# A change to a kernel

A Trainium2 kernel in raw Bass. Each change is traced through the code before it is run; then its result is given, and at the end why.

## The inputs

From the reference program:

~~~python
kernel_name = 'mk_seq_postln_d1_jaxref_r8_f9eae1'
_drawn_inputs = setup_inputs
def setup_inputs(seed: int=0):
    np.random.seed(seed)
    _w = jnp.asarray
    def _L0_attn_setup():
        import jax, jax.numpy as jnp
        import numpy as np
        import math
        B, S, HID = (2, 500, 128)
        H, W, STRIDE = (16, 64, 32)
        D = HID // H
        key = jax.random.key(seed)
        ks = jax.random.split(key, 10)
        std = 0.02
        inp = {'hidden_states': jax.random.normal(ks[0], (B, S, HID), dtype=jnp.float32), 'Wq': jax.random.normal(ks[1], (HID, HID), dtype=jnp.float32) * std, 'bq': jnp.zeros((HID,), dtype=jnp.float32), 'Wk': jax.random.normal(ks[2], (HID, HID), dtype=jnp.float32) * std, 'bk': jnp.zeros((HID,), dtype=jnp.float32), 'Wv': jax.random.normal(ks[3], (HID, HID), dtype=jnp.float32) * std, 'bv': jnp.zeros((HID,), dtype=jnp.float32), 'Wo': jax.random.normal(ks[4], (HID, HID), dtype=jnp.float32) * std, 'bo': jnp.zeros((HID,), dtype=jnp.float32), 'pos_bias': jax.random.normal(ks[5], (H, W, W), dtype=jnp.float32) * std}
        return inp
    _L0_attn_in = _L0_attn_setup()
    def _L0_ffn_setup():
        import jax, jax.numpy as jnp
        import numpy as np
        TOP_K = 2
        key = jax.random.key(seed)
        k0, k1, k2, k3, k4 = jax.random.split(key, 5)
        B, S, D, H, E = (4, 256, 128, 256, 8)
        x = jax.random.normal(k0, (B, S, D), dtype=jnp.float32)
        router_w = jax.random.normal(k1, (E, D), dtype=jnp.float32) * D ** (-0.5)
        w_gate = jax.random.normal(k2, (E, D, H), dtype=jnp.float32) * D ** (-0.5)
        w_up = jax.random.normal(k3, (E, D, H), dtype=jnp.float32) * D ** (-0.5)
        w_down = jax.random.normal(k4, (E, H, D), dtype=jnp.float32) * H ** (-0.5)
        return {'x': x, 'router_w': router_w, 'w_gate': w_gate, 'w_up': w_up, 'w_down': w_down}
    _L0_ffn_in = _L0_ffn_setup()
    _d = {'L0_attn_hidden_states': _L0_attn_in['hidden_states'], 'L0_attn_Wq': _L0_attn_in['Wq'], 'L0_attn_bq': _L0_attn_in['bq'], 'L0_attn_Wk': _L0_attn_in['Wk'], 'L0_attn_bk': _L0_attn_in['bk'], 'L0_attn_Wv': _L0_attn_in['Wv'], 'L0_attn_bv': _L0_attn_in['bv'], 'L0_attn_Wo': _L0_attn_in['Wo'], 'L0_attn_bo': _L0_attn_in['bo'], 'L0_attn_pos_bias': _L0_attn_in['pos_bias'], 'L0_ffn_router_w': _L0_ffn_in['router_w'], 'L0_ffn_w_gate': _L0_ffn_in['w_gate'], 'L0_ffn_w_up': _L0_ffn_in['w_up'], 'L0_ffn_w_down': _L0_ffn_in['w_down']}
    _x0 = _d['L0_attn_hidden_states']
    _d['L0_attn_hidden_states'] = jax.random.normal(jax.random.fold_in(jax.random.key(seed), 1), (32, 256, 128), dtype=_x0.dtype)
    del _x0
    return _d
def setup_inputs(seed=0):
    import zlib
    import numpy as np
    out = dict(_drawn_inputs(seed))
    spreads = {'L0_attn_bq': (0.0, 0.8),
     'L0_attn_bk': (0.0, 2.0),
     'L0_attn_bv': (0.0, 0.1),
     'L0_attn_bo': (0.0, 0.1)}
    factors = {'L0_attn_Wq': 7.716, 'L0_attn_Wk': 7.525, 'L0_attn_pos_bias': 26.638}
    for name, (base, spread) in spreads.items():
        noise = np.random.default_rng([zlib.crc32(name.encode()), seed]).standard_normal(out[name].shape)
        drawn = base * np.exp(spread * noise) if base else spread * noise
        out[name] = jnp.asarray(drawn.astype(out[name].dtype))
    for name, factor in factors.items():
        out[name] = (out[name] * factor).astype(out[name].dtype)
    return out
~~~

## The kernel

This version passes the check below. Parts that the changes do not touch are left out, as marked.

~~~python
from contextlib import ExitStack
import math
import concourse.bass as bass
from concourse import mybir
F32 = mybir.dt.float32
F32R = mybir.dt.float32r
F16 = mybir.dt.float16
BF16 = mybir.dt.bfloat16
U32 = mybir.dt.uint32
I32 = mybir.dt.int32
ALU = mybir.AluOpType
ACT = mybir.ActivationFunctionType
AX_X = mybir.AxisListType.X
P = 128
B, S, DM = 32, 256, 128
H, W, STRIDE = 16, 64, 32
D = DM // H
E, HID = 8, 256
WIDE = DM + E
EPS = 1e-5
EULER = 2.718281828459045
SCALE = 1.0 / float(D) ** 0.5
STEPS = B // 2
TOK = 2 * S
TT = TOK // P
CHUNKS = B * S // TOK
HALF = 256
HT = HALF // P
N_TOK = B * S
TOP = 2
ROW = DM + 2
PARTS = N_TOK // HALF
REGION = N_TOK + HALF
FULL = TOP * N_TOK // HALF
SPARE = E - 1
SLOT_CHUNKS = FULL + SPARE
KNOWN = STEPS - 4
FIRST = ((KNOWN + 1) * TOP * TOK - E * (HALF - 1) + HALF - 1) // HALF
REST = SLOT_CHUNKS - FIRST
AHEAD = CHUNKS
XBUF = 8
HBUF = 4
RBUF = 8
WBUF = 3
LATE = 2
G = 4
C = 4
BY_POOL = (4, 7, 10, 13)
UNITS = [(0, 64), (128, 192), (256, 320), (384, 448), (32, 96), (160, 416), (288, 352)]
NU = len(UNITS)
SHARES = [(1.0, 0.5), (0.5, 0.5), (0.5, 1.0 / 3.0), (2.0 / 3.0, 1.0)]
TURNS = NU + 2
def share(first_token):
    w = (first_token % S) // STRIDE
    return 0 if w == 0 else 3 if w == 6 else 2 if w == 5 else 1
def place(j, g):
    return 8 * (j // 2) + 2 * g + j % 2
def build(nc, x, wq, bq, wk, bk, wv, bv, wo, bo, bias, bias_t, rw_t, wg, wu, wd, out):
    scratch = nc.dram_tensor("scratch", (2, 2, 4, C, D * G, TOK), F16, kind="Internal").ap()
    slots = nc.dram_tensor("slots", (E * REGION + SPARE * HALF, ROW), F32, kind="Internal").ap()
    results = nc.dram_tensor("results", (TOP * N_TOK + (E + SPARE) * HALF, DM), F32, kind="Internal").ap()
    results_steps = results[0:TOP * N_TOK, :].rearrange("(i p t c) d -> i p (t c d)", t=TT, p=P, c=TOP)
    x_steps = x.rearrange("b s d -> (b s) d").rearrange("(i t p) d -> i p t d", t=TT, p=P)
    out_steps = out.rearrange("b s d -> (b s) d").rearrange("(i p t) d -> i p (t d)", t=TT, p=P)
    with ExitStack() as ctx:
        def sb(name, shape, dt=F32):
            return ctx.enter_context(nc.sbuf_tensor(name, shape, dt))
        def sem(name):
            return ctx.enter_context(nc.semaphore(name))
        both = ctx.enter_context(nc.psum_tensor("both", [P, 2, 512], F32))
        bank = [both[:, i, :] for i in range(2)]
        quarter_ps = both[:, :, :].rearrange("p b (h c) -> p (b h) c", h=2)
        score_ps = ctx.enter_context(nc.psum_tensor("score_ps", [P, 2, 512], F32))
        scoret_ps = ctx.enter_context(nc.psum_tensor("scoret_ps", [P, 2, 512], F32))
        o_ps = ctx.enter_context(nc.psum_tensor("o_ps", [P, 512], F32))
        ctx_ps = ctx.enter_context(nc.psum_tensor("ctx_ps", [P, 512], F32))
        ident = sb("ident", [P, P])
        fold_f = sb("fold_f", [P, P])
        fold = sb("fold", [P, P], F16)
        half = sb("half", [P, P], BF16)
        diag = sb("diag", [P, 2, 4, 64])
        minus_half = sb("minus_half", [P, TT])
        w_q, w_k = (sb(n, [P, P]) for n in ("w_q", "w_k"))
        w_v, w_o = (sb(n, [P, WIDE]) for n in ("w_v", "w_o"))
        b_oc = sb("b_oc", [P, 1])
        r_sums = sb("r_sums", [P, 2, E])
        b_q, b_k, b_v, b_qs = (sb(n, [P, 1]) for n in ("b_q", "b_k", "b_v", "b_qs"))
        b_o = sb("b_o", [P, P])
        bias_hl = sb("bias_hl", [P, 2, 1024], F16)
        wgu_sb = sb("wgu_sb", [P, E, 2, 2 * HID])
        wd_sb = sb("wd_sb", [P, E, 2, P])
        lane = sb("lane", [P, E])
        counts = sb("counts", [P, 2, E])
        rows_sb = sb("rows_sb", [P, 2, TOP, TT, ROW])
        slot_at = sb("slot_at", [P, 2, TOP * TT], U32)
        fill_at = sb("fill_at", [P, E], I32)
        result_at = [sb(f"result_at{n}", [P, HT], U32) for n in range(RBUF)]
        expert_at, first_at = sb("expert_at", [P, SLOT_CHUNKS], I32), sb("first_at", [P, SLOT_CHUNKS], I32)
        attention = ExitStack()
        def sb(name, shape, dt=F32):
            return attention.enter_context(nc.sbuf_tensor(name, shape, dt))
        x_sb = sb("x_sb", [P, 2, TT, P])
        xb_sb = sb("xb_sb", [P, 2, TT, P])
        xt_sb = sb("xt_sb", [P, 2, TOK])
        qk_f = sb("qk_f", [P, 2, TOK])
        qk_hl = sb("qk_hl", [P, 2, 2, TOK], F16)
        v_sb = sb("v_sb", [P, 2, NU, H, 2, D + 1])
        neg_max = sb("neg_max", [P, 2, 2, NU, H // 2])
        maxt_sb = sb("maxt_sb", [NU * H, P], BF16)
        max_rows = sb("max_rows", [P, NU * H // 2, 64], BF16)
        prob = sb("prob", [P, 2, 1024])
        recip = sb("recip", [P, 8, 2])
        o_sb = sb("o_sb", [P, 2, 2, 8, D])
        ctxt_sb = sb("ctxt_sb", [P, TOK])
        res = sb("res", [P, TT, P])
        stats = sb("stats", [P, TT, 6])
        mean_var = sb("mean_var", [P, TT, 2])
        ve = sb("ve", [P, TT])
        rstd = sb("rstd", [P, TT])
        shift1 = sb("shift1", [P, TT])
        tri = sb("tri", [P, P], BF16)
        ones = sb("ones", [P, P], BF16)
        euler = sb("euler", [P, TOP * TT])
        x_logit, sum_logit = sb("x_logit", [P, 2, TT, E]), sb("sum_logit", [P, TT, E])
        mean_logit = sb("mean_logit", [P, TT, E])
        logit, top = sb("logit", [P, TT, E]), sb("top", [P, TT, E])
        top_at = sb("top_at", [P, TT, E], U32)
# ... lines 128 to 142 left out
        blocks = products_in.enter_context(nc.sbuf_tensor("blocks", [P, 2, 2, G, 4, TOK], F16))
        stack = products_in.enter_context(nc.sbuf_tensor("stack", [P, 2, 2, G, TOK], F16))
# ... lines 145 to 154 left out
        fill = sb("fill", [P, E, HT, ROW])
        early, wide, turned = [0], [0], [0]
        qk_free = qk_f[:, :, :].rearrange("p n t -> p (n t)")
        hl_free = qk_hl[:, :, :, :].rearrange("p n h t -> p (n h t)").bitcast(F32)
        xt_free = xt_sb[:, 0, :]
        region, marks, upto, number = (reuse(qk_free, early, *n) for n in ((E,), (E, PARTS), (E, E), (FIRST, E)))
        taken, full, cum, jump, ahead, rem, rise = (reuse(qk_free, early, E) for _ in range(7))
        first_of = reuse(qk_free, early, E + 1)
        over, at_most, summed = (reuse(hl_free, wide, *n) for n in ((E, PARTS), (E, E), (E, E)))
        past = reuse(hl_free, wide, FIRST, E)
        jumps = reuse(xt_free, turned, FIRST, E)
        first_f, expert_k = (reuse(xt_free, turned, FIRST) for _ in range(2))
        expert_f, expert_of, used, unused, spare_at, spare_of, at_f = (reuse(hl_free, wide, REST) for _ in range(7))
        rows_made = sem("rows_made")
        chain, neg_done, expo_done = sem("chain"), sem("neg_done"), sem("expo_done")
        wo_ps1, wo_turned, sums_made, r_ps, r_ready = sem("wo_ps1"), sem("wo_turned"), sem("sums_made"), sem("r_ps"), sem("r_ready")
        rank_ps, scattered = sem("rank_ps"), [sem(f"scattered{n}") for n in range(2)]
        qk_in, bqk_in, consts_in = sem("qk_in"), sem("bqk_in"), sem("consts_in")
        ident_made, v_cleared = sem("ident_made"), sem("v_cleared")
        bias_in = sem("bias_in")
        made = sem("made")
        first_constants = sem("first_constants")
        constants = sem("constants")
        bqs_ready = sem("bqs_ready")
        dve_made = sem("dve_made")
        x_in = sem("x_in")
        xt_ps = sem("xt_ps")
        xt_ready = sem("xt_ready")
        qk_ps, qk_copied = sem("qk_ps"), sem("qk_copied")
        v_ps, v_copied = sem("v_ps"), sem("v_copied")
        halves = sem("halves")
        xb_ready = sem("xb_ready")
        scratched = sem("scratched")
        w_turned = sem("w_turned")
        s_stacked = sem("s_stacked")
        t_stacked = sem("t_stacked")
        cleared = sem("cleared")
        rows_cleared = sem("rows_cleared")
        s_ready, max_done = sem("s_ready"), sem("max_done")
        maxt_ps, maxt_ready, rows_in = sem("maxt_ps"), sem("maxt_ready"), sem("rows_in")
        st_ready, exp_done, pv_done = sem("st_ready"), sem("exp_done"), sem("pv_done")
        recip_done, norm_done = sem("recip_done"), sem("norm_done")
        ctx_done, ctxt_ready, wo_ps = sem("ctx_done"), sem("ctxt_ready"), sem("wo_ps")
        res_done, stats_done, mv_done = sem("res_done"), sem("stats_done"), sem("mv_done")
        ve_done, rstd_done, x1_done = sem("ve_done"), sem("rstd_done"), sem("x1_done")
        shift1_done = sem("shift1_done")
        w_in, rw_in = sem("w_in"), sem("rw_in")
        w_high, w_low, w_ready = sem("w_high"), sem("w_low"), sem("w_ready")
        load_in, xt2_ps = [sem(f"load_in{n}") for n in range(XBUF)], sem("xt2_ps")
        x_high, x_low = sem("x_high"), sem("x_low")
        tables, table_at, filled, made_tables = sem("tables"), sem("table_at"), sem("filled"), sem("made_tables")
# ... lines 206 to 214 left out
        N_QK, N_CONST = 2, 4
        LINKS = 16
        def after(eng, semaphore, count):
            if not isinstance(count, int) or count > 0:
                eng.wait_ge(semaphore, count)
        def settle(eng):
            eng.nop(nofuse=True)
        def there(k):
            return not isinstance(k, int) or k < STEPS
        def all_steps(eng, step):
            for i in range(STEPS):
                step(i, i % 2, i == 0, i == STEPS - 1)
        def scratch_free(eng, k):
            after(eng, s_stacked, 80 * (k - 1))
            settle(eng)
            after(eng, t_stacked, 80 * (k - 1))
            settle(eng)
        def store_half(eng, k, par, n, copies=range(C)):
            eng.wait_ge(halves, 4 * k + 2 * n + 2)
            eng.nop(nofuse=True)
            for c in copies:
                part = c % 2 if n == 0 else c // 2
                eng.dma_start(scratch[par, n, :, c, :, :].rearrange("j r t -> r j t"),
                              qk_hl[:, n, part, :]).then_inc(scratched, 16)
        def block_in(eng, par, n, j, signal):
            eng.dma_start(blocks[32 * j:32 * j + 32, par, 1 - n, :, j, :],
                          scratch[par, 1 - n, j].rearrange("c (d g) t -> (c d) g t", g=G)).then_inc(signal, 16)
# ... lines 242 to 246 left out
        def scatter(k, n):
            nc.gpsimd.indirect_dma_start(slots, bass.IndirectOffsetOnAxis(ap=slot_at[:, k % 2, n:n + 1], axis=0),
                                         rows_sb[:, k % 2, n // TT, n % TT, :], None).then_inc(scattered[k % 2], 16)
        def ranks_ps(k):
            return bank[1 if there(k + 2) else 0][:, HALF:2 * HALF]
        def residual_ps(k):
            if there(k + 1):
                return [(quarter_ps[:, :, 0:WIDE], 0, TT)]
            return [(bank[0][:, 0:3 * WIDE].rearrange("p (t c) -> p t c", c=WIDE), 0, 3),
                    (o_ps[:, HALF:HALF + WIDE].unsqueeze(1), 3, TT)]
        def table_value(eng, table, s, largest):
            return eng.value_load(table[0:1, s:s + 1], min_val=0, max_val=largest)
        def turned_scores(i, u):
            return scoret_ps if there(i + 1) or u % 2 == 0 else score_ps
        def turned_ps(s):
            return bank[1 if s < 2 * HT * HBUF or s % 2 else 0][:, 0:HALF]
        attention.close()
        def sb(name, shape, dt=F32):
            return ctx.enter_context(nc.sbuf_tensor(name, shape, dt))
        total_sb = sb("total_sb", [P, 4, TT, DM])
        stats2, mv2 = sb("stats2", [P, 2, TT, 6]), sb("mv2", [P, 4, TT, 2])
        ve2, rstd2, shift2 = sb("ve2", [P, TT]), sb("rstd2", [P, 4, TT]), sb("shift2", [P, 4, TT])
        y_sb = sb("y_sb", [P, 4, TT, DM])
        with nc.Block() as block:
            @block.sync
            def _(sp):
                def load(k, par):
                    after(sp, xt_ps, k)
                    settle(sp)
                    after(sp, xb_ready, k - 1)
                    settle(sp)
                    sp.dma_start(x_sb[:, par, :, :], x_steps[k]).then_inc(x_in, 16)
                load(0, 0)
                for n, src in enumerate((wq, wk)):
                    sp.dma_start(qk_f[:, n, 0:P], src).then_inc(qk_in, 16)
                for dst, src in ((b_q, bq), (b_k, bk)):
                    sp.dma_start(dst[:, :], src.rearrange("(j r a) -> r j a", j=4, a=1),
                                 allow_slow_non_contiguous=True).then_inc(bqk_in, 16)
                for dst, src in ((w_v, wv), (w_o, wo)):
                    sp.dma_start(dst[:, 0:DM], src).then_inc(consts_in, 16)
                sp.dma_start(b_v[:, :], bv.rearrange("(p a) -> p a", a=1)).then_inc(consts_in, 16)
                sp.dma_start(b_o[:, :], bo.rearrange("(a d) -> a d", a=1).to_broadcast([P, DM])).then_inc(consts_in, 16)
                sp.dma_start(w_v[:, DM:WIDE], rw_t).then_inc(rw_in, 16)
                sp.dma_start(b_oc[:, :], bo.rearrange("(p a) -> p a", a=1)).then_inc(rw_in, 16)
                for n, src in ((0, bias), (1, bias_t)):
                    for rows in (0, 64):
                        sp.dma_start(prob[rows:rows + 64, n, :], src).then_inc(bias_in, 16)
                def halves_out(k, par):
                    scratch_free(sp, k)
                    store_half(sp, k, par, 0)
                    store_half(sp, k, par, 1, range(2))
                def landed(k):
                    sp.wait_ge(scratched, 16 * 2 * C * (k + 1))
                    settle(sp)
                def stacks(k, par, n, signal, js=range(4)):
                    after(sp, signal, 80 * k)
                    settle(sp)
                    if isinstance(k, int) and k < 2:
                        sp.wait_ge(cleared, k + 1)
                        settle(sp)
                    sp.dma_start(stack[:, par, n, :, :],
                                 scratch[par, n].rearrange("j c (d g) t -> (j c d) g t", g=G)).then_inc(signal, 16)
                    for j in js:
                        block_in(sp, par, n, j, signal)
                def stacks_s(k, par):
                    after(sp, s_ready, NU * (k - 1))
                    settle(sp)
                    stacks(k, par, 0, s_stacked)
                def stacks_t(k, par):
                    after(sp, st_ready, NU * (k - 1))
                    settle(sp)
                    stacks(k, par, 1, t_stacked)
                def weights():
                    sp.dma_start(wgu_sb[:, :, 1, 0:HID], wg.rearrange("e d h -> d e h")).then_inc(w_in, 16)
                    sp.dma_start(wgu_sb[:, :, 1, HID:2 * HID], wu.rearrange("e d h -> d e h")).then_inc(w_in, 16)
                    sp.dma_start(wd_sb[:, :, :, :], wd.rearrange("e (n p) d -> p e n d", p=P)).then_inc(w_in, 16)
                def rows(k):
                    after(sp, st_ready, NU * k)
                    settle(sp)
                    sp.wait_ge(maxt_ready, k + 1)
                    settle(sp)
                    for a in range(2):
                        sp.dma_start(max_rows[a:a + 65:64, :, :], maxt_sb[:, 64 * a:64 * a + 64]).then_inc(rows_in, 16)
                def step(i, par, first, last):
                    if there(i + 1):
                        stacks_t(i + 1, 1 - par)
                    if there(i + 2):
                        halves_out(i + 2, par)
                    if there(i + 2):
                        landed(i + 2)
                        stacks_s(i + 2, par)
                    if there(i + 3):
                        load(i + 3, 1 - par)
                    if there(i + 1):
                        rows(i + 1)
                load(1, 1)
                store_half(sp, 0, 0, 0)
                landed(0)
                stacks(0, 0, 0, s_stacked, range(2))
                stacks_t(0, 0)
                load(2, 0)
                store_half(sp, 1, 1, 0)
                landed(1)
                stacks_s(1, 1)
                sp.wait_ge(rows_cleared, 1)
                rows(0)
                weights()
                all_steps(sp, step)
                def spare_fills():
                    sp.wait_ge(fill_made, 2)
                    settle(sp)
                    for n in range(SPARE):
                        at = E * REGION + n * HALF
                        sp.dma_start(slots[at:at + HALF, :].rearrange("(p t) c -> p t c", p=P),
                                     fill[:, n, :, :]).then_inc(filled, 16)
                def expert_fills():
                    sp.wait_ge(fill_made, 3)
                    sp.wait_ge(tables_begun, 1)
                    settle(sp)
                    for e in range(E):
                        at = sp.value_load(fill_at[0:1, e:e + 1], min_val=REGION * e, max_val=REGION * e + N_TOK)
                        sp.dma_start(slots[bass.ds(at, HALF), :].rearrange("(p t) c -> p t c", p=P),
                                     fill[:, e, :, :]).then_inc(filled, 16)
                def slots_in(s):
                    after(sp, scaled, s + 1 - XBUF)
                    settle(sp)
# ... lines 373 to 396 left out
                    sp.wait_ge(y_out[n], 16 * CHUNKS // 4)
            @block.gpsimd
            def _(pool):
                count = [0]
                def link(ins):
                    count[0] += 1
                    ins.then_inc(made, 1)
                    pool.wait_ge(made, count[0])
                link(pool.memset(ident[:, :], 0.0))
                link(pool.affine_select(out=ident[:, :], in_=ident[:, :], compare_op=ALU.not_equal, fill=1.0, base=0,
                                        pattern=[[-1, P]], channel_multiplier=1))
                pool.memset(minus_half[:, :], -0.5).then_inc(ident_made, 1)
                link(pool.memset(fold_f[:, :], 0.0))
                for base in (0, 64, -64):
                    link(pool.affine_select(out=fold_f[:, :], in_=fold_f[:, :], compare_op=ALU.not_equal, fill=1.0,
                                            base=base, pattern=[[-1, P]], channel_multiplier=1))
                link(pool.tensor_copy(fold[:, :], fold_f[:, :]))
                windows = half[:, :].rearrange("p (a q) -> p a q", a=2)
                link(pool.memset(half[:, :], 0.0))
                link(pool.affine_select(out=windows, in_=windows, compare_op=ALU.not_equal, fill=1.0, base=0,
                                        pattern=[[-1, 2], [0, 64]], channel_multiplier=1))
                pool.affine_select(out=windows, in_=windows, compare_op=ALU.not_equal, fill=1.0, base=-64,
                                   pattern=[[-1, 2], [0, 64]], channel_multiplier=1).then_inc(first_constants, 1)
                pool.wait_ge(first_constants, 1)
                def add_bias(k, par):
                    pool.wait_ge(x_in, 16 * (k + 1))
                    after(pool, res_done, k - 1)
                    settle(pool)
                    pool.tensor_tensor(xb_sb[:, par, :, :], x_sb[:, par, :, :],
                                       b_o[:, :].unsqueeze(1).to_broadcast([P, TT, P]), ALU.add).then_inc(xb_ready, 1)
                def split(k, ns=range(2)):
                    after(pool, scratched, 16 * 2 * C * k)
                    for n in ns:
                        pool.wait_ge(qk_copied, 2 * k + n + 1)
                        settle(pool)
                        pool.tensor_copy(qk_hl[:, n, 0, :], qk_f[:, n, :]).then_inc(halves, 1)
                        pool.wait_ge(halves, 4 * k + 2 * n + 1)
                        pool.tensor_tensor(qk_hl[:, n, 1, :], qk_f[:, n, :], qk_hl[:, n, 0, :], ALU.subtract).then_inc(halves, 1)
                def deviation(k):
                    pool.wait_ge(mv_done, k + 1)
                    settle(pool)
                    pool.tensor_scalar(ve[:, :], mean_var[:, :, 1], EPS, None, ALU.add).then_inc(ve_done, 1)
                    pool.wait_ge(ve_done, k + 1)
                    after(pool, x1_done, k)
                    settle(pool)
                    pool.tensor_tensor(rstd[:, :], ve[:, :], minus_half[:, :], ALU.pow).then_inc(rstd_done, 1)
                def powers(k):
                    pool.wait_ge(neg_done, k + 1)
                    settle(pool)
                    pool.tensor_tensor(expo[:, :], euler[:, :], neg_top[:, :], ALU.pow).then_inc(expo_done, 1)
                def table_constants():
                    pool.wait_ge(halves, 4 * STEPS)
                    settle(pool)
                    pool.iota(region, pattern=[[REGION, E]], base=0, channel_multiplier=0,
# ... lines 451 to 470 left out
                def behind(i, u):
                    pool.wait_ge(pv_done, NU * i + u + 1)
                    settle(pool)
                def step(i, par, first, last):
                    if last:
                        make_fill()
                    if i >= 3:
                        pool.wait_ge(st_ready, NU * i + 1)
                        settle(pool)
                        scatter(i - 3, NU)
                    if last:
                        deviation(i - 1)
                    if there(i + 2):
                        split(i + 2)
                    if i >= 2:
                        routed(i - 2)
                        behind(i, 1)
                        scatter(i - 2, 0)
                    if there(i + 1):
                        add_bias(i + 1, 1 - par)
                    if not (first or last):
                        deviation(i - 1)
                    if i >= 2:
                        scatter(i - 2, 1)
                        if last:
                            behind(i, 2)
                            scatter(i - 2, 2)
                            scatter(i - 2, 3)
                        else:
                            for u in range(2, 4):
                                behind(i, u)
                                scatter(i - 2, u)
                    if not first:
                        powers(i - 1)
                    if i == STEPS - 3:
                        table_constants()
                    if last:
                        for n in range(TT, TOP * TT):
                            scatter(i - 2, n)
                        routed(i - 1)
                        for n in range(TOP * TT):
                            scatter(i - 1, n)
                    elif i >= 2:
                        for u in range(4, NU):
                            behind(i, u)
                            scatter(i - 2, u)
# ... lines 517 to 546 left out
                for s in range(SLOT_CHUNKS):
# ... lines 548 to 550 left out
                    if s == 4:
                        powers(STEPS - 1)
                    if 14 <= s < 14 + 2 * TOP * TT and s % 2 == 0:
                        if s == 14:
                            routed(STEPS - 1)
# ... lines 556 to 572 left out
            def _(act):
# ... lines 574 to 577 left out
                def xt_copy(k, par):
                    act.wait_ge(xt_ps, k + 1)
                    after(act, v_ps, k - 1)
                    act.copy(xt_sb[:, par, :], bank[1][:, :]).then_inc(xt_ready, 1)
                def qk_copy(k):
                    for n, (b, s) in enumerate(((b_qs, SCALE), (b_k, 1.0))):
                        act.wait_ge(qk_ps, 2 * k + n + 1)
                        after(act, halves, 4 * k - 2 + 2 * n)
                        act.activation(qk_f[:, n, :], bank[n][:, :], ACT.Identity, bias=b[:, :], scale=s).then_inc(qk_copied, 1)
                def values_of(par, units, quarter, a, src, tiles, rows=32):
                    dst = slice(32 * quarter, 32 * quarter + rows)
                    return act.copy(v_sb[dst, par, units, :, a, 0:D],
                                    quarter_ps[32 * src:32 * src + rows, tiles, 0:P].rearrange("p t (h d) -> p t h d", d=D))
                def v_copy(k, par, part):
                    if part == 0:
                        act.wait_ge(v_ps, k + 1)
                        after(act, pv_done, NU * (k - 1))
                        act.copy(x_logit[:, k % 2, :, :], quarter_ps[:, :, DM:WIDE])
                        for a in range(2):
                            values_of(par, slice(0, TT), 2 * a, a, 2 * a, slice(0, TT), 64)
                    elif part == 1:
                        for quarter in range(2):
                            values_of(par, slice(TT, NU), quarter, 0, quarter + 1, slice(0, 3))
                    else:
                        values_of(par, slice(4, 7, 2), 2, 1, 3, slice(0, 3, 2))
                        values_of(par, slice(4, 7, 2), 3, 1, 0, slice(1, 4, 2))
                        values_of(par, slice(5, 6), 2, 1, 1, slice(3, 4))
                        values_of(par, slice(5, 6), 3, 1, 2, slice(3, 4)).then_inc(v_copied, 1)
                def router_sums():
                    act.wait_ge(r_ps, 1)
                    act.copy(w_o[:, DM:WIDE], o_ps[:, 0:E])
                    act.copy(r_sums[:, :, :].rearrange("p a e -> p (a e)"), o_ps[:, E:3 * E]).then_inc(r_ready, 1)
                def norm(k, ts):
                    if ts[0] == 0:
                        act.wait_ge(shift1_done, k + 1)
                        after(act, scattered[k % 2], 16 * TOP * TT * (k // 2))
                        settle(act)
                    for t in ts:
                        last = act.activation(rows_sb[:, k % 2, 0, t, 0:DM], res[:, t, :], ACT.Identity,
                                              bias=shift1[:, t:t + 1], scale=rstd[:, t:t + 1])
                    if ts[-1] == TT - 1:
                        last.then_inc(x1_done, 1)
                def ctx_copy(k):
                    act.wait_ge(ctx_done, NU * (k + 1))
                    after(act, wo_ps, k)
                    act.activation(ctxt_sb[:, :], ctx_ps[:, :], ACT.Identity, bias=b_v[:, :], scale=1.0).then_inc(ctxt_ready, 1)
                def step(i, par, first, last):
                    if not first:
                        ctx_copy(i - 1)
                    for u in range(NU):
                        act.wait_ge(st_ready, NU * i + u + 1)
                        after(act, pv_done, NU * i + u - 1)
                        act.activation(prob[:, (par + u) % 2, :], turned_scores(i, u)[:, :, :].rearrange("p b c -> p (b c)"),
                                       ACT.Exp).then_inc(exp_done, 1)
                        if u == 0 and first:
                            xt_copy(2, 0)
                        if u == (1 if first else 0) and there(i + 2):
                            qk_copy(i + 2)
                        if 2 <= u < 5 and there(i + 1):
                            v_copy(i + 1, 1 - par, u - 2)
                        if u == 3 and there(i + 2):
                            scratch_free(act, i + 2)
                            store_half(act, i + 2, par, 1, range(2, C))
                        if u in ((2, 3) if last else (5, 6)) and not first:
                            norm(i - 1, (0, 1) if u in (2, 5) else (2, 3))
                        if u == 5 and 4 <= i < 4 + E:
                            weights_high(i - 4)
                        if u == 5 and last:
                            act.wait_ge(w_low, E)
                            act.wait_ge(tables, 1)
                            weights_in(0, expert_of(0))
                    if there(i + 3):
                        xt_copy(i + 3, 1 - par)
                def weights_high(e):
                    if e == 0:
                        act.wait_ge(w_in, 48)
                    act.copy(wgu_sb[:, e, 0, :].bitcast(F32R), wgu_sb[:, e, 1, :]).then_inc(w_high, 1)
                def expert_of(s):
                    return table_value(act, expert_at, s, E - 1)
                def weights_in(s, e):
                    after(act, up_ps, s + 1 - WBUF)
                    settle(act)
                    act.copy(w_slot[:, s % WBUF, :, :], wgu_sb[:, e, :, :]).then_inc(w_ready, 1)
                def high(s):
                    act.wait_ge(xt2_ps, s + 1)
                    after(act, up_ps, s + 1 - HBUF)
                    settle(act)
                    act.copy(x_hi[:, s % HBUF, :], turned_ps(s)).then_inc(x_high, 1)
                def silu(s):
                    act.wait_ge(gate_ps, s + 1)
                    after(act, h_done, s - 1)
                    act.activation(silu_sb[:, s % 2, :], (score_ps, scoret_ps)[s % 2][:, 0, :], ACT.Silu).then_inc(silu_done, 1)
# ... lines 670 to 673 left out
                qk_copy(0)
                store_half(act, 0, 0, 1)
                xt_copy(1, 1)
                act.wait_ge(cleared, 1)
# ... lines 678 to 684 left out
                for part in range(3):
                    v_copy(0, 0, part)
                store_half(act, 1, 1, 1)
                act.wait_ge(wo_ps1, 1)
                act.copy(ctxt_sb[:, 0:P], o_ps[:, HALF:HALF + P]).then_inc(wo_turned, 1)
# ... lines 690 to 720 left out
            def _(dve):
                def clear(par):
                    dve.memset(blocks[:, par, :, :, :, :].rearrange("p n g j t -> p (n g j t)").bitcast(F32),
                               0.0).then_inc(cleared, 1)
# ... lines 725 to 743 left out
                def maximum(k, par, v, ps=score_ps):
                    dve.wait_ge(s_ready, NU * k + v + 1)
                    dve.tensor_reduce(neg_max[:, par, :, v, :], ps[:, :, :].rearrange("p b (h k) -> p b h k", k=W),
                                      AX_X, ALU.max, negate=True).then_inc(max_done, 1)
                def max_copy(k):
                    dve.wait_ge(maxt_ps, k + 1)
                    after(dve, rows_in, 32 * k)
                    dve.tensor_copy(maxt_sb[:, :], bank[0][0:NU * H, 0:P]).then_inc(maxt_ready, 1)
                def normalise(i, par, u):
                    n = NU * i + u
# ... lines 754 to 760 left out
                def residual(k, par):
                    dve.wait_ge(wo_ps, k + 1)
                    dve.wait_ge(xb_ready, k + 1)
                    after(dve, x1_done, k)
                    for ps, t0, t1 in residual_ps(k):
                        dve.tensor_tensor(sum_logit[:, t0:t1, :], ps[:, :, DM:WIDE], x_logit[:, par, t0:t1, :], ALU.add)
                        last = dve.tensor_tensor(res[:, t0:t1, :], ps[:, :, 0:DM], xb_sb[:, par, t0:t1, :], ALU.add)
                    last.then_inc(res_done, 1)
                def deviations(k):
# ... lines 770 to 784 left out
                def second_rows(k):
                    dve.wait_ge(x1_done, k + 1)
                    settle(dve)
                    dve.tensor_copy(rows_sb[:, k % 2, 1, :, 0:DM], rows_sb[:, k % 2, 0, :, 0:DM]).then_inc(rows_made, 1)
                def link(ins, k, n):
                    ins.then_inc(chain, 1)
                    dve.wait_ge(chain, LINKS * k + n)
                    settle(dve)
# ... lines 793 to 848 left out
                def step(i, par, first, last):
                    for u in range(TURNS):
                        if there(i + 1):
                            v = u if first else u + 1
                            if v < NU:
                                maximum(i + 1, 1 - par, v)
                            if u == (NU if first else NU - 1):
                                max_copy(i + 1)
                        if u == NU and there(i + 2):
                            maximum(i + 2, par, 0)
                        if u == 0 and last:
                            residual(i - 1, 1 - par)
                            deviations(i - 1)
                        if 1 <= u <= NU:
                            normalise(i, par, u - 1)
                        if u == 6 and 4 <= i < 4 + E:
                            weights_low(i - 4)
                        if u == 6 and i == STEPS - 2:
                            count_known(par)
                        if not (first or last):
                            if u == 1:
                                residual(i - 1, 1 - par)
                            if u == 2:
                                deviations(i - 1)
                            if u == 3:
                                top_a(i - 1)
                            if u == 4:
                                shift_x1(i - 1)
                                top_b(i - 1)
                            if u == 5:
                                gates(i - 1)
                            if u == 6:
                                places(i - 1, 1 - par)
                            if u == 8:
                                second_rows(i - 1)
                        if last:
                            if u == 1:
                                shift_x1(i - 1)
                                place_known_a()
                            if u == 2:
                                place_known_b()
                            if u == 3:
                                top_a(i - 1)
                                top_b(i - 1)
                            if u == 4:
                                gates(i - 1)
                            if u == 5:
                                places(i - 1, 1 - par)
                                second_rows(i - 1)
# ... lines 898 to 903 left out
                def tied(ins):
                    done[0] += 1
                    ins.then_inc(made_tables, 1)
                    dve.wait_ge(made_tables, done[0])
# ... lines 908 to 919 left out
                def place_known_a():
                    tied(dve.tensor_tensor(past, number, cum.unsqueeze(1).to_broadcast([P, FIRST, E]), ALU.is_ge))
                    tied(dve.tensor_reduce(expert_k, past, AX_X, ALU.add))
# ... lines 923 to 948 left out
                def sum_left():
                    tied(dve.tensor_scalar(jump, rise, -float(HALF), float(REGION), ALU.mult, ALU.add))
                    tied(dve.tensor_tensor(summed, at_most, rem.unsqueeze(1).to_broadcast([P, E, E]), ALU.mult))
                    tied(dve.tensor_reduce(cum, summed, AX_X, ALU.add))
                def place_rest_a():
                    tied(dve.tensor_tensor(past[:, 0:REST, :], number[:, 0:REST, :],
                                           cum.unsqueeze(1).to_broadcast([P, REST, E]), ALU.is_ge))
                    tied(dve.tensor_reduce(expert_f, past[:, 0:REST, :], AX_X, ALU.add))
                def place_rest_b():
                    tied(dve.tensor_tensor(jumps[:, 0:REST, :], past[:, 0:REST, :],
                                           jump.unsqueeze(1).to_broadcast([P, REST, E]), ALU.mult))
                    tied(dve.tensor_reduce(first_f[:, 0:REST], jumps[:, 0:REST, :], AX_X, ALU.add))
                def place_rest_c():
                    tied(dve.tensor_scalar(at_f, number[:, 0:REST, 0], first_of[:, 0:1], float(HALF), ALU.add, ALU.mult))
                    tied(dve.tensor_tensor(at_f, at_f, first_f[:, 0:REST], ALU.add))
                    tied(dve.tensor_scalar(used, expert_f, float(E), None, ALU.is_lt))
# ... lines 965 to 1054 left out
                def summed_by(k):
                    return len([n for n in range(k + 1) if (n in BY_POOL) == (k in BY_POOL)])
                choices(0)
                for k in range(CHUNKS):
# ... lines 1059 to 1061 left out
                        last = dve.bn_stats(stats2[:, k % 2, t, :], total_sb[:, k % 4, t, :])
                    last.then_inc(stats2_done, 1)
                    if 0 < k < CHUNKS - 1 and k + 1 not in BY_POOL:
                        choices(k + 1)
                    dve.wait_ge(stats2_done, k + 1)
                    after(dve, shift2_done, k - 3)
                    for t in range(TT):
                        last = dve.bn_aggr(mv2[:, k % 4, t, :], stats2[:, k % 2, t, :])
                    last.then_inc(mv2_done, 1)
                    if k == 0:
                        choices(1)
                    if k:
                        shift(k - 1)
                k = CHUNKS - 1
                shift(k)
                after(dve, y_out[k % 4], 16 * (k // 4))
                settle(dve)
                for t in range(2, TT):
                    last = dve.tensor_scalar(y_sb[:, k % 4, t, :], total_sb[:, k % 4, t, :], mv2[:, k % 4, t, 0:1],
                                             rstd2[:, k % 4, t:t + 1], ALU.subtract, ALU.mult)
                last.then_inc(last_rows, 1)
            @block.tensor
            def _(pe):
                pe.wait_ge(ident_made, 1)
                def turn_x(k, par):
                    pe.wait_ge(x_in, 16 * (k + 1))
                    if k == 1:
                        pe.wait_ge(qk_copied, 2)
                    elif k >= 2:
                        pe.wait_ge(v_copied, k - 1)
                        after(pe, chain, LINKS * (k - 4) + 13)
                    for t in range(TT):
                        last = pe.transpose(bank[1][:, t * P:(t + 1) * P], x_sb[:, par, t, :], ident[:, :])
                    last.then_inc(xt_ps, 1)
                def project_qk(k, par):
                    after(pe, maxt_ready, k - 1)
                    pe.wait_ge(xt_ready, k + 1)
                    if k == 1:
                        pe.wait_ge(qk_copied, 2)
                    for n, w in enumerate((w_q, w_k)):
                        if k == 0:
                            pe.wait_ge(w_turned, n + 1)
                        pe.matmul(bank[n][:, :], w[:, :], xt_sb[:, par, :], start=True, stop=True).then_inc(qk_ps, 1)
                def router_products():
                    pe.wait_ge(rw_in, 32)
                    pe.wait_ge(wo_turned, 1)
                    pe.wait_ge(sums_made, 2)
                    for n, part in enumerate((0, 2, 1)):
                        last = pe.matmul(o_ps[:, n * E:(n + 1) * E], ctxt_sb[:, part * P:(part + 1) * P], w_v[:, DM:WIDE],
                                         start=True, stop=True)
                    last.then_inc(r_ps, 1)
                def ranks(k):
                    pe.wait_ge(chain, LINKS * k + 7)
                    pe.wait_ge(res_done, k + 1)
                    if there(k + 2):
                        pe.wait_ge(v_copied, k + 3)
                    width = (TT + 1) * E
                    m = member[:, :, :].rearrange("p t e -> p (t e)")
# ... lines 1120 to 1151 left out
                def bias_t(i, u):
                    after(pe, exp_done, NU * i + u - (0 if there(i + 1) or u == 0 else 1))
                    for n in range(2):
                        pe.matmul(turned_scores(i, u)[:, n, :], fold[:, :], bias_hl[:, 1, n * 512:n * 512 + 512],
                                  start=True, stop=False, skip_group_check=True)
# ... lines 1157 to 1192 left out
                def context(i, par, u):
# ... lines 1194 to 1197 left out
                    for a in range(2):
                        t0 = UNITS[u][a]
                        for e in range(2):
                            rows = slice(64 * e, 64 * e + 64)
                            last = pe.matmul(ctx_ps[rows, t0:t0 + W],
                                             o_sb[:, (par + u) % 2, a, :, :].rearrange("p h d -> p (h d)"),
                                             diag[:, e, share(t0), :], start=(u == 0 and a == 0), stop=(u == NU - 1),
                                             skip_group_check=True)
                    last.then_inc(ctx_done, 1)
                def project_out(k):
                    pe.wait_ge(ctxt_ready, k + 1)
                    if there(k + 1):
                        pe.wait_ge(maxt_ready, k + 2)
                    after(pe, chain, LINKS * (k - 1) + 13)
                    if there(k + 3):
                        pe.wait_ge(qk_copied, 2 * (k + 4))
                    if k == 0:
# ... lines 1215 to 1219 left out
                def turn_maxima(k, par):
                    pe.wait_ge(max_done, NU * (k + 1))
                    pe.wait_ge(v_copied, k + 1)
                    pe.transpose(bank[0][0:NU * H, 0:P], neg_max[:, par, :, :, :].rearrange("p n u h -> p (n u h)"),
                                 ident[:, :]).then_inc(maxt_ps, 1)
                def step(i, par, first, last):
                    for u in range(TURNS):
                        if u < NU:
                            if u or first:
                                bias_t(i, u)
                            v = u if first else u + 1
                            if there(i + 1) and v < NU:
                                bias_s(i + 1, v)
                            scores_t(i, par, u)
                            if there(i + 1) and v < NU:
                                scores(i + 1, 1 - par, v)
                        if u == (NU if first else NU - 1) and there(i + 1):
                            turn_maxima(i + 1, 1 - par)
                        if u == 0:
                            if first:
                                turn_x(2, 0)
                            elif last:
                                project_out(i - 1)
                            elif there(i + 2):
                                project_qk(i + 2, par)
                        if u == NU and there(i + 2):
                            bias_s(i + 2, 0)
                        if u == NU and there(i + 2):
                            scores(i + 2, par, 0)
                        if u == NU + 1:
                            if there(i + 1):
                                bias_t(i + 1, 0)
                        if u == NU and there(i + 3):
                            turn_x(i + 3, 1 - par)
                        if u == NU and last:
                            turn(0)
                        if first and u == 2:
                            pe.wait_ge(constants, 1)
                        if u >= 2:
                            context(i, par, u - 2)
                        if last and u == 5:
                            ranks(i - 1)
                        if 1 <= u <= NU:
                            values(i, par, u - 1)
                        if u == 1 and first:
                            project_qk(2, 0)
                        if u == 1 and not (first or last):
                            project_out(i - 1)
                        if u == 2 and there(i + 1):
                            project_v(i + 1, 1 - par)
                        if u == 5 and not (first or last):
                            ranks(i - 1)
                def turn(s):
# ... lines 1273 to 1281 left out
                    for q in range(HT):
                        last = pe.transpose(turned_ps(s)[:, q * P:(q + 1) * P], xin[:, s % XBUF, q, 0:DM], ident[:, :])
                    last.then_inc(xt2_ps, 1)
                def gate_up(s):
# ... lines 1286 to 1315 left out
                project_v(0, 0)
                pe.transpose(o_ps[:, HALF:HALF + P], w_o[:, 0:DM], ident[:, :]).then_inc(wo_ps1, 1)
                pe.wait_ge(dve_made, 2)
                for v in range(NU):
# ... lines 1320 to 1341 left out
def kernel(**inputs):
# ... lines 1343 to 1363 left out
    for name, v in arrays.items():
        v = np.ascontiguousarray(v)
        feeds[f"in_{name}"] = v
        args.append(nc.dram_tensor(f"in_{name}", v.shape, mb.dt.from_np(v.dtype), kind="ExternalInput").ap())
    args.append(nc.dram_tensor("out_0", (B, S, DM), mb.dt.float32, kind="ExternalOutput").ap())
# ... lines 1369 to 1372 left out
~~~

## The check

Each version is built for the chip and then run in the instruction-level simulator with its race detector on. The run must end, and the outputs must be finite and agree with the reference within bounds. A version can fail by a data race, a semaphore race, a deadlock, NaN or inf, wrong values, a read of memory that it has not written, or a refusal by the build. The simulator fills memory that was never written with NaN and refuses most reads of bytes that still belong to an earlier tile. The race detector takes semaphore waits and drains, with what follows from them, as order. Queue order serves between TensorE's matmuls and transposes, except in the row-tile case below; on another engine it does not order a compute instruction's write after an earlier compute instruction's read, whatever the distance. It also counts as data races, when nothing orders them, two engines on one PSUM bank and 32-partition quadrant, reads included; two matmuls from different row tiles of one tiling mode into one bank and quadrant; and two Pool instructions in which different Q7 cores both read or both write the same 16 partitions, the cores being counted from each operand's start partition. A wait on an engine's compute instruction covers its earlier compute instructions. Most reads of SBUF or PSUM bytes last written under another tensor's name are refused, padding included.

## Change 1, to the kernel above

~~~diff
--- before.py
+++ after.py
@@ -39,6 +39,7 @@
 REST = SLOT_CHUNKS - FIRST
 AHEAD = CHUNKS
 XBUF = 8
+XDEEP = 3
 HBUF = 4
 RBUF = 8
 WBUF = 3
@@ -99,7 +100,7 @@
         attention = ExitStack()
         def sb(name, shape, dt=F32):
             return attention.enter_context(nc.sbuf_tensor(name, shape, dt))
-        x_sb = sb("x_sb", [P, 2, TT, P])
+        x_sb = sb("x_sb", [P, XDEEP, TT, P])
         xb_sb = sb("xb_sb", [P, 2, TT, P])
         xt_sb = sb("xt_sb", [P, 2, TOK])
         qk_f = sb("qk_f", [P, 2, TOK])
@@ -177,7 +178,7 @@
         constants = sem("constants")
         bqs_ready = sem("bqs_ready")
         dve_made = sem("dve_made")
-        x_in = sem("x_in")
+        x_in = [sem(f"x_in{n}") for n in range(XDEEP)]
         xt_ps = sem("xt_ps")
         xt_ready = sem("xt_ready")
         qk_ps, qk_copied = sem("qk_ps"), sem("qk_copied")
@@ -270,13 +271,13 @@
         with nc.Block() as block:
             @block.sync
             def _(sp):
-                def load(k, par):
-                    after(sp, xt_ps, k)
+                def load(k):
+                    after(sp, xt_ps, k + 1 - XDEEP)
                     settle(sp)
-                    after(sp, xb_ready, k - 1)
+                    after(sp, xb_ready, k + 1 - XDEEP)
                     settle(sp)
-                    sp.dma_start(x_sb[:, par, :, :], x_steps[k]).then_inc(x_in, 16)
-                load(0, 0)
+                    sp.dma_start(x_sb[:, k % XDEEP, :, :], x_steps[k]).then_inc(x_in[k % XDEEP], 16)
+                load(0)
                 for n, src in enumerate((wq, wk)):
                     sp.dma_start(qk_f[:, n, 0:P], src).then_inc(qk_in, 16)
                 for dst, src in ((b_q, bq), (b_k, bk)):
@@ -294,7 +295,7 @@
                 def halves_out(k, par):
                     scratch_free(sp, k)
                     store_half(sp, k, par, 0)
-                    store_half(sp, k, par, 1, range(2))
+                    store_half(sp, k, par, 1)
                 def landed(k):
                     sp.wait_ge(scratched, 16 * 2 * C * (k + 1))
                     settle(sp)
@@ -328,6 +329,8 @@
                     for a in range(2):
                         sp.dma_start(max_rows[a:a + 65:64, :, :], maxt_sb[:, 64 * a:64 * a + 64]).then_inc(rows_in, 16)
                 def step(i, par, first, last):
+                    if there(i + 3):
+                        load(i + 3)
                     if there(i + 1):
                         stacks_t(i + 1, 1 - par)
                     if there(i + 2):
@@ -335,16 +338,14 @@
                     if there(i + 2):
                         landed(i + 2)
                         stacks_s(i + 2, par)
-                    if there(i + 3):
-                        load(i + 3, 1 - par)
                     if there(i + 1):
                         rows(i + 1)
-                load(1, 1)
+                load(1)
                 store_half(sp, 0, 0, 0)
                 landed(0)
                 stacks(0, 0, 0, s_stacked, range(2))
                 stacks_t(0, 0)
-                load(2, 0)
+                load(2)
                 store_half(sp, 1, 1, 0)
                 landed(1)
                 stacks_s(1, 1)
@@ -419,10 +420,10 @@
                                    pattern=[[-1, 2], [0, 64]], channel_multiplier=1).then_inc(first_constants, 1)
                 pool.wait_ge(first_constants, 1)
                 def add_bias(k, par):
-                    pool.wait_ge(x_in, 16 * (k + 1))
+                    pool.wait_ge(x_in[k % XDEEP], 16 * (k // XDEEP + 1))
                     after(pool, res_done, k - 1)
                     settle(pool)
-                    pool.tensor_tensor(xb_sb[:, par, :, :], x_sb[:, par, :, :],
+                    pool.tensor_tensor(xb_sb[:, par, :, :], x_sb[:, k % XDEEP, :, :],
                                        b_o[:, :].unsqueeze(1).to_broadcast([P, TT, P]), ALU.add).then_inc(xb_ready, 1)
                 def split(k, ns=range(2)):
                     after(pool, scratched, 16 * 2 * C * k)
@@ -635,9 +636,6 @@
                             qk_copy(i + 2)
                         if 2 <= u < 5 and there(i + 1):
                             v_copy(i + 1, 1 - par, u - 2)
-                        if u == 3 and there(i + 2):
-                            scratch_free(act, i + 2)
-                            store_half(act, i + 2, par, 1, range(2, C))
                         if u in ((2, 3) if last else (5, 6)) and not first:
                             norm(i - 1, (0, 1) if u in (2, 5) else (2, 3))
                         if u == 5 and 4 <= i < 4 + E:
@@ -1084,14 +1082,14 @@
             def _(pe):
                 pe.wait_ge(ident_made, 1)
                 def turn_x(k, par):
-                    pe.wait_ge(x_in, 16 * (k + 1))
+                    pe.wait_ge(x_in[k % XDEEP], 16 * (k // XDEEP + 1))
                     if k == 1:
                         pe.wait_ge(qk_copied, 2)
                     elif k >= 2:
                         pe.wait_ge(v_copied, k - 1)
                         after(pe, chain, LINKS * (k - 4) + 13)
                     for t in range(TT):
-                        last = pe.transpose(bank[1][:, t * P:(t + 1) * P], x_sb[:, par, t, :], ident[:, :])
+                        last = pe.transpose(bank[1][:, t * P:(t + 1) * P], x_sb[:, k % XDEEP, t, :], ident[:, :])
                     last.then_inc(xt_ps, 1)
                 def project_qk(k, par):
                     after(pe, maxt_ready, k - 1)
~~~

### Trace

1. The hunks, in order.
 - The constant `XDEEP = 3` is added.
 - `x_sb` goes from 2 slots to 3.
 - `x_in` becomes a list of three semaphores.
 - `load(k)` loses `par`, waits for `k + 1 - XDEEP` on `xt_ps` and `xb_ready`, and writes slot `k % XDEEP`.
 - `halves_out` has SP store all four copies of half 1.
 - In SP's `step`, `load(i + 3)` moves from after `stacks_s` to the front. The prologue calls lose their second argument.
 - Pool's `add_bias` waits on `x_in[k % XDEEP]` and reads slot `k % XDEEP`.
 - ACT's block at `u == 3` (`scratch_free` and the store of copies 2 and 3) goes.
 - PE's `turn_x` waits on the per-slot semaphore and reads the per-slot buffer.

2. Is a slot free when `load` refills it? Slot `k % 3` last held chunk k-3. Its readers are `turn_x(k-3)`, which takes `xt_ps` to k-2, and `add_bias(k-3)`, which takes `xb_ready` to k-2. The waits are for k+1-3 = k-2 on both.
 - k=0, 1, 2: counts -2, -1, 0, so `after` emits nothing, and the slots are fresh.
 - k=3: slot 0, both semaphores at 1, so chunk 0 has been read.
 - k=9: slot 0, waits for 7, so chunk 6 has been read.
 - k=15: slot 0, waits for 13, so chunk 12 has been read.

 Each wait is met only by completed reads, so no refill overtakes a reader.

3. Semaphore values. Chunk k is the (k//3+1)-th load on `x_in[k % 3]`, and the waits are for `16 * (k // XDEEP + 1)`. For k=2 that is 16 on `x_in[2]`, for k=5 it is 32, and for k=15 it is 96 on `x_in[0]` (chunks 0, 3, 6, 9, 12, 15). Could a later load's partial increments meet an earlier wait? The Trainium skill's DMA page warns of exactly this for two DMAs sharing a semaphore. Load k+3 is issued only after `xt_ps` and `xb_ready` reach k+1, and both follow the waits for chunk k. One load per semaphore is in flight, which is the one-per-slot form that page asks for.

4. Does moving `load(i + 3)` to the front of SP's step block anything that the wait needs? At step i it waits for `xt_ps >= i+1` and `xb_ready >= i+1`.
 - `turn_x(i)` for i >= 3 runs in PE step i-3, at `u == NU`, long past.
 - `add_bias(i)` runs in Pool step i-1, after `split(i+1)`, and from i=3 after `behind(i-1, 1)` too. `split(i+1)` needs `scratched >= 128*(i+1)`, whose DMAs belong to chunks up to i, and `qk_copied` from ACT step i-1. The `pv_done` it needs comes from PE step i-1, fed by stacks of chunk i-1 that SP issued earlier.
 - `res_done >= i-1` comes from `residual(i-2)` in DVE step i-1.

 Nothing there waits for SP's step i. At i=0 both counts are 1, from chunk 0. At i=12, the last load, they are 13: `add_bias(12)` is in Pool step 11. No cycle arises from these waits.

5. Does a later SP instruction lose order that the old stronger load wait supplied? The old wait gave `xt_ps >= i+3` and `xb_ready >= i+2`, ahead of `rows(i+1)`. `rows(i+1)` reads `maxt_sb` under `maxt_ready >= i+2`, and overwrites `max_rows` after `st_ready >= NU*(i+1)`, its own guards. `stacks_t` waits `st_ready`, `stacks_s` waits `s_ready`, and `halves_out` waits `scratch_free` and `halves`. In the prologue, `load(2)` now has no wait, and `store_half(sp, 1, 1, 0)` behind it waits for `halves >= 6` itself. `weights()` writes `wgu_sb[:, :, 1, :]` and `wd_sb`, which no printed line fills otherwise. None of these leaned on the load wait.

6. `scratched` accounting. Every chunk must give 8 DMAs, 128 counts. Chunks 0 and 1: SP stores four copies of half 0, and ACT's `store_half(act, 0, 0, 1)` and `store_half(act, 1, 1, 1)` store four of half 1. Chunks 2 to 15: SP stores 4 + 4 with the default `copies=range(C)`. Total per chunk is 128, so `landed(k)` at `16 * 2 * C * (k + 1)` and `split(k)` at `16 * 2 * C * k` still match. For n=1, `part = c // 2` gives 0, 0, 1, 1: copies 2 and 3 carry part 1, as ACT stored before.

7. Are the two stores that changed engine ordered? Reads of `qk_hl[:, 1, 1, :]` follow `halves >= 4*k+4`, which is the second subtract. Writes to `scratch[par, 1]` follow `scratch_free`: `s_stacked` and `t_stacked` at 80*(k-1), all stack and block DMAs through chunk k-2, which used this parity. At k=2 both are 80; at k=15, 1120. The t-stack DMAs of chunk i are one step older than `stacks_t(i+1)`, so SP does not wait for its own future. SP already waited for `halves >= 4*k+4` for copies 0 and 1, so the move brings no new wait to it. Pool rewrites `qk_hl` only after `scratched` for the whole previous chunk, and these DMAs are counted there.

8. Which order does ACT lose? The removed block made it wait for `s_stacked` and `t_stacked` at 80*(i+1) and `halves` at 4*(i+2)+4. What follows on ACT:
 - `Exp` waits `st_ready` and `pv_done`.
 - `v_copy` parts 0 and 1 (u=2 and 3) came before the block; part 2 continues under part 0's `v_ps` and `pv_done` waits.
 - `norm` waits `shift1_done` and `scattered`.
 - `ctx_copy` waits `ctx_done` and `wo_ps`.
 - `xt_copy(i+3)` waits `xt_ps` and `after(act, v_ps, k - 1)` with k=i+3; PE read that `xt_sb` slot for chunk i+1 before that value.
 - `qk_copy(i+3)` rewrites `qk_f[:, n]` and waits `halves` at 4k-2+2n. For k=3 that is 10 and 12: both Pool reads of each part of chunk 2.
 - `weights_in(0, ...)` in the last step follows `st_ready` up to 15*7+6, so PE has consumed stacks newer than the removed counts covered.

 The removed waits protected only the removed stores, as far as the printed lines show.

9. Space and overlays. `x_sb` grows by TT*P*4 = 2048 bytes per partition. The long-lived tensors come to about 60.5 KB, the printed attention tensors with three slots to about 62 KB, and `blocks` plus `stack` to 81920 bytes: about 204.4 KB against about 212,800 bytes. Lines 128 to 142 and 145 to 154 hold further tensors, so the total cannot be closed; some 8 KB remains before them.

 After `attention.close()`, `total_sb` (8192 bytes) now covers `x_sb` (6144) and 2048 of `xb_sb`. The small statistics end near 8656 and `y_sb` near 16848, over the rest of `xb_sb`, `xt_sb` and part of `qk_f`. Before, that range reached slightly into `qk_hl`. The new pairing is statistics and the start of `y_sb` over `xb_sb`, last read by `residual(STEPS-1)`. `xb_sb` was already fully under `total_sb`, whose first values precede any statistics or `y_sb` write. The overlay therefore likely needs no new order.

10. Operand legality. `x_sb[:, k % XDEEP, t, :]` is a [128,128] fp32 SBUF operand at partition 0 for the transpose, and Pool reads SBUF only. Both readers use the load's index. Two more semaphores are needed; the printed ones number well below the 256 of the core.

11. Weighing. No fault was met. The riskiest new access is the refill of `x_sb[:, k % XDEEP]` issued early in SP's step; `after(sp, xt_ps, k + 1 - XDEEP)` and `after(sp, xb_ready, k + 1 - XDEEP)` close it. The remaining doubt is the unseen part of the space total and unseen waits on ACT or PE. The forecast is a pass.

Verdict before the run: it passes the check (chance of passing: 86 in 100).

### Result

The version passed the check.

## Why change 1 passed

A near version failed with a semaphore race:

~~~text
SemaphoreRace: SP (I-71) increments semaphore 123:x_in from 16 to 32 and is not ordered after PE (I-10266)'s wait for it >= 16, which can be met by SP (I-54) (incremented it to 16) and also by this update: on hardware the wait may pass after either.
~~~

From that version to this one:

~~~diff
--- before.py
+++ after.py
@@ -179,5 +179,5 @@
         bqs_ready = sem("bqs_ready")
         dve_made = sem("dve_made")
-        x_in = sem("x_in")
+        x_in = [sem(f"x_in{n}") for n in range(XDEEP)]
         xt_ps = sem("xt_ps")
         xt_ready = sem("xt_ready")
@@ -277,5 +277,5 @@
                     after(sp, xb_ready, k + 1 - XDEEP)
                     settle(sp)
-                    sp.dma_start(x_sb[:, k % XDEEP, :, :], x_steps[k]).then_inc(x_in, 16)
+                    sp.dma_start(x_sb[:, k % XDEEP, :, :], x_steps[k]).then_inc(x_in[k % XDEEP], 16)
                 load(0)
                 for n, src in enumerate((wq, wk)):
@@ -421,5 +421,5 @@
                 pool.wait_ge(first_constants, 1)
                 def add_bias(k, par):
-                    pool.wait_ge(x_in, 16 * (k + 1))
+                    pool.wait_ge(x_in[k % XDEEP], 16 * (k // XDEEP + 1))
                     after(pool, res_done, k - 1)
                     settle(pool)
@@ -1083,5 +1083,5 @@
                 pe.wait_ge(ident_made, 1)
                 def turn_x(k, par):
-                    pe.wait_ge(x_in, 16 * (k + 1))
+                    pe.wait_ge(x_in[k % XDEEP], 16 * (k // XDEEP + 1))
                     if k == 1:
                         pe.wait_ge(qk_copied, 2)
~~~

With three slots, `load(0)`, `load(1)` and `load(2)` carry no effective wait: `k + 1 - XDEEP` is -2, -1 and 0, and `after` emits nothing. `load(0)` and `load(1)` can be in flight together, and so can `load(1)` and `load(2)`; `load(2)` stands behind `landed(0)`, which needs chunk 0. On one `x_in`, the wait for 16 could then be met by increments of another load. The message shows it: SP (I-71) takes `x_in` from 16 to 32, unordered with the PE wait for >= 16 that SP (I-54) should meet. I-54 is likely `load(0)` and I-71 likely `load(1)`; the message names no lines.

What keeps the version right is `.then_inc(x_in[k % XDEEP], 16)` with waits for `16 * (k // XDEEP + 1)`. The next load on the same semaphore is chunk k+3, issued after `xt_ps` and `xb_ready` reach k+1, so after both waits for chunk k.

In the kernel before the change, `load(1, 1)` waited for `xt_ps` >= 1, and each later load for `xt_ps` >= k and `xb_ready` >= k-1, which ordered it after PE's wait for the load before it. That load had then landed in full, so one load at a time was in flight on the shared semaphore.

The rule comes from the message, and the Trainium skill's DMA page gives its ground: increments come from up to 16 engines that finish independently, so with two buffers in flight on one semaphore a wait for the first one's count can be met by the other's increments. On a chip the shared form could let PE or Pool read a chunk before it has landed (not run).

The trace in hindsight. The forecast was right. Step 3 decided it: one load per semaphore in flight, since load k+3 follows both waits for chunk k. Step 2's refill counts hold on recount, as do step 6's 8 stores and 128 counts per chunk. Step 9 rested on left-out tensor lines for the space total, which the build's acceptance settles; its overlay is settled for the simulator only. Steps 5 and 8 speak only for printed lines, and the run shows no race there.

To carry over. When a DMA prefetch is deepened by loosening its slot waits, check whether two loads can now be in flight on one semaphore; if so, and a wait counts only some of them, give each slot its own, with the wait value counted by uses of that slot.
